# A change to a kernel

A Trainium2 kernel in raw Bass. Each change is traced through the code before it is run; then its result is given, and at the end why.

## The reference

~~~python
import numpy as np
import jax
import jax.numpy as jnp
def _softmax(x, axis=-1):
    return jax.nn.softmax(x, axis=axis)
def _gelu(x):
    return jax.nn.gelu(x, approximate=True)
def _silu(x):
    return jax.nn.silu(x)
def _sigmoid(x):
    return jax.nn.sigmoid(x)
def _layernorm(x, axis=-1, eps=1e-05):
    m = jnp.mean(x, axis=axis, keepdims=True)
    v = jnp.var(x, axis=axis, keepdims=True)
    return (x - m) / jnp.sqrt(v + eps)
def _scatter_add(tgt, idx, src, axis=0):
    return tgt.at[idx].add(src)
def _segment_sum(src, seg, n):
    return jax.ops.segment_sum(src, seg, n)
kernel_name = 'mk_rec_standalone_d1_rec_r8_303928'
def setup_inputs(seed: int=0):
    np.random.seed(seed)
    _w = jnp.asarray
    def _rec_inputs():
        import jax
        import jax.numpy as jnp
        _rk = jax.random.key(seed)
        r_inputs = -0.000154849 + 1.00019 * jax.random.normal(jax.random.fold_in(_rk, 1), (512, 40, 64), jnp.float32)
        return r_inputs
    r_inputs = _rec_inputs()
    def _L0_rec_setup():
        import jax, jax.numpy as jnp
        import numpy as np
        FIELD_NUM = 40
        EMBED_DIM = 64
        BATCH = 256
        _I, _J = np.triu_indices(FIELD_NUM, k=1)
        PAIR_I = jnp.asarray(_I)
        PAIR_J = jnp.asarray(_J)
        key = jax.random.key(seed)
        k1, k2 = jax.random.split(key)
        inputs = jax.random.normal(k1, (BATCH, FIELD_NUM, EMBED_DIM), dtype=jnp.float32)
        w = jax.random.normal(k2, (EMBED_DIM, EMBED_DIM), dtype=jnp.float32) * (1.0 / EMBED_DIM) ** 0.5
        return {'inputs': inputs, 'w': w}
    _L0_rec_all = _L0_rec_setup()
    _L0_rec_in = {k: v for k, v in _L0_rec_all.items() if k in ('w',)}
    del _L0_rec_all
    return {'r_inputs': r_inputs, 'L0_rec_w': _L0_rec_in['w']}
def reference(r_inputs, L0_rec_w):
    import jax
    import jax.numpy as jnp
    def _L0_rec_ref(inputs, w):
        import jax, jax.numpy as jnp
        import numpy as np
        FIELD_NUM = 40
        EMBED_DIM = 64
        BATCH = 256
        _I, _J = np.triu_indices(FIELD_NUM, k=1)
        PAIR_I = jnp.asarray(_I)
        PAIR_J = jnp.asarray(_J)
        xw = jnp.einsum('bfd,de->bfe', inputs, w)
        p = xw[:, PAIR_I, :] * inputs[:, PAIR_J, :]
        B = inputs.shape[0]
        return p.reshape(B, -1)
    y = _L0_rec_ref(r_inputs, L0_rec_w)
    return y
_drawn_inputs = setup_inputs
def setup_inputs(seed=0):
    import zlib
    import numpy as np
    out = dict(_drawn_inputs(seed))
    spreads = {}
    factors = {}
    for name, (base, spread) in spreads.items():
        noise = np.random.default_rng([zlib.crc32(name.encode()), seed]).standard_normal(out[name].shape)
        drawn = base * np.exp(spread * noise) if base else spread * noise
        out[name] = jnp.asarray(drawn.astype(out[name].dtype))
    for name, factor in factors.items():
        out[name] = (out[name] * factor).astype(out[name].dtype)
    return out
~~~

## The kernel

This version passes the check below.

~~~python
from contextlib import ExitStack
import concourse.bass as bass
from concourse import mybir
F32 = mybir.dt.float32
ALU = mybir.AluOpType
P = 128
BANK = 512
PAIR = 2
GROUP = 8
EARLY_PART = 4
DMA_DONE = 16
LAST_FIELDS = 20
LINE = 256
CHUNK_FIELDS = [2, 3, 4, 4, 5, 9, 14, 4, 5, 6, 8, 15, 4, 5, 6, 8, 16, 4, 5, 6, 8, 15]
SLOTS = 4
def rec_pair_products(nc: bass.Bass, x: bass.AP, w: bass.AP, out: bass.AP):
    batch, fields, dim = x.shape
    tiles = batch // P
    groups = fields // GROUP
    row = fields * dim
    assert batch == tiles * P and fields == groups * GROUP and PAIR * dim == P
    def pair_start(i):
        return i * (fields - 1) - i * (i - 1) // 2
    fields_in_order = [(t, i, t * pair_start(fields - 1) + pair_start(i)) for t in range(tiles) for i in range(fields - 1)]
    assert sum(CHUNK_FIELDS) == len(fields_in_order)
    chunk_firsts = [sum(CHUNK_FIELDS[:c]) for c in range(len(CHUNK_FIELDS))]
    chunks = [fields_in_order[first:first + count] for first, count in zip(chunk_firsts, CHUNK_FIELDS)]
    chunk_start = [chunk[0][2] for chunk in chunks] + [tiles * pair_start(fields - 1)]
    chunk_pairs = [end - start for start, end in zip(chunk_start, chunk_start[1:])]
    slot_pairs = [max(chunk_pairs[s::SLOTS]) for s in range(SLOTS)]
    group_last_chunk = [max(c for c, chunk in enumerate(chunks) for t, i, _ in chunk if t * groups + i // GROUP == n)
                        for n in range(tiles * groups)]
    later_groups = [(t, g) for t in range(tiles) for g in range(groups)][1:]
    x_rows = x.rearrange("(p t) f d -> p (t f d)", t=tiles)
    out_rows = out.rearrange("(p t) c -> p (t c)", t=tiles)
    early = GROUP * dim
    most = tiles * row - LAST_FIELDS * dim
    with ExitStack() as ctx:
        def sbuf(name, shape):
            return ctx.enter_context(nc.sbuf_tensor(name, shape, F32, align_bytes=LINE))
        def psum(name, shape):
            return ctx.enter_context(nc.psum_tensor(name, shape, F32))
        def sem(name):
            return ctx.enter_context(nc.semaphore(name))
        ident = sbuf("ident", [P, P])
        w_twice = sbuf("w_twice", [P, dim])
        x_sb = sbuf("x_sb", [P, tiles * row])
        xw_sb = sbuf("xw_sb", [P, row])
        xT_sb = sbuf("xT_sb", [P, 2, GROUP // PAIR, P])
        xwT_sb = sbuf("xwT_sb", [P, 2, GROUP // PAIR, P])
        products = [sbuf(f"products{s}", [P, slot_pairs[s] * dim]) for s in range(SLOTS)]
        xT_ps = [psum(f"xT_ps{n}", [P, GROUP // PAIR, P]) for n in range(2)]
        xwT_ps = [psum(f"xwT_ps{n}", [P, GROUP // PAIR, P]) for n in range(2)]
        xw_ps = [psum(f"xw_ps{n}", [P, GROUP // PAIR, P]) for n in range(2)]
        first_ps = psum("first_ps", [P, PAIR, BANK])
        ident_zeroed = sem("ident_zeroed")
        ident_ready = sem("ident_ready")
        w_landed = [sem("w_landed0"), sem("w_landed1")]
        x_first_early_landed = sem("x_first_early_landed")
        x_first_late_landed = sem("x_first_late_landed")
        x_second_landed = sem("x_second_landed")
        x_most_landed = sem("x_most_landed")
        x_last_landed = sem("x_last_landed")
        first_turned = sem("first_turned")
        first_turned_copied = sem("first_turned_copied")
        first_projected = sem("first_projected")
        first_ready = sem("first_ready")
        turned = sem("turned")
        turned_copied = sem("turned_copied")
        projected = sem("projected")
        projected_copied = sem("projected_copied")
        turned_back = sem("turned_back")
        xw_ready = sem("xw_ready")
        chunk_ready = sem("chunk_ready")
        slot_free = [sem(f"slot_free{s}") for s in range(SLOTS)]
        def sync_program(sp):
            sp.dma_start(x_sb[:, 0:early], x_rows[:, 0:early]).then_inc(x_first_early_landed, DMA_DONE)
            sp.dma_start(x_sb[:, early:row], x_rows[:, early:row]).then_inc(x_first_late_landed, DMA_DONE)
            sp.dma_start(x_sb[:, row:2 * row], x_rows[:, row:2 * row]).then_inc(x_second_landed, DMA_DONE)
            sp.dma_start(x_sb[:, 2 * row:most], x_rows[:, 2 * row:most]).then_inc(x_most_landed, DMA_DONE)
            sp.dma_start(x_sb[:, most:tiles * row], x_rows[:, most:tiles * row]).then_inc(x_last_landed, DMA_DONE)
            sp.wait_ge(x_most_landed, DMA_DONE)
            for c, pairs in enumerate(chunk_pairs):
                slot = c % SLOTS
                sp.wait_ge(chunk_ready, c + 1)
                sp.dma_start(out_rows[:, chunk_start[c] * dim:chunk_start[c + 1] * dim],
                             products[slot][:, 0:pairs * dim]).then_inc(slot_free[slot], DMA_DONE)
            for slot in range(SLOTS):
                sp.wait_ge(slot_free[slot], DMA_DONE * len(chunks[slot::SLOTS]))
        def gpsimd_program(pool):
            nc.gpsimd.memset(ident[:, :], 0.0).then_inc(ident_zeroed, 1)
            pool.wait_ge(ident_zeroed, 1)
            nc.gpsimd.affine_select(out=ident[:, :], in_=ident[:, :], compare_op=ALU.not_equal, fill=1.0, base=0,
                                    pattern=[[-1, P]], channel_multiplier=1).then_inc(ident_ready, 1)
        def tensor_program(pe):
            def turn_first_part(part):
                for k in range(EARLY_PART // PAIR):
                    at = (part * EARLY_PART + k * PAIR) * dim
                    last = nc.tensor.transpose(xT_ps[part][:, k, :], x_sb[:, at:at + P], ident[:, :])
                last.then_inc(first_turned, 1)
            def project_first_side(part, side):
                d_rows = slice(side * dim, (side + 1) * dim)
                for pair in range(EARLY_PART // PAIR):
                    last = nc.tensor.matmul(first_ps[:, side, pair * dim:(pair + 1) * dim],
                                            xT_sb[d_rows, part, pair, :], w_twice[d_rows, :], start=True, stop=True)
                last.then_inc(first_projected, 1)
            def first_group():
                turn_first_part(0)
                turn_first_part(1)
                pe.wait_ge(first_turned_copied, 1)
                for side, landed in enumerate(w_landed):
                    pe.wait_ge(landed, DMA_DONE)
                    project_first_side(0, side)
                pe.wait_ge(first_turned_copied, 2)
                for side in range(PAIR):
                    pe.wait_ge(first_ready, side + 1)
                    project_first_side(1, side)
            def turn(n):
                t, g = later_groups[n]
                for k in range(GROUP // PAIR):
                    at = t * row + (g * GROUP + k * PAIR) * dim
                    last = nc.tensor.transpose(xT_ps[n % 2][:, k, :], x_sb[:, at:at + P], ident[:, :])
                last.then_inc(turned, 1)
            def project(n):
                pe.wait_ge(turned_copied, n + 1)
                for side in range(PAIR):
                    d_rows = slice(side * dim, (side + 1) * dim)
                    last = nc.tensor.matmul(xwT_ps[n % 2][d_rows, :, :], w_twice[d_rows, :], xT_sb[d_rows, n % 2, :, :],
                                            start=True, stop=True)
                last.then_inc(projected, 1)
            def turn_back(n):
                pe.wait_ge(projected_copied, n + 1)
                for k in range(GROUP // PAIR):
                    last = nc.tensor.transpose(xw_ps[n % 2][:, k, :], xwT_sb[:, n % 2, k, :], ident[:, :])
                last.then_inc(turned_back, 1)
            def x_of_group(n):
                if n == 0:
                    pe.wait_ge(x_first_late_landed, DMA_DONE)
                elif later_groups[n] == (1, 0):
                    pe.wait_ge(x_second_landed, DMA_DONE)
                elif later_groups[n] == (2, 0):
                    pe.wait_ge(x_most_landed, DMA_DONE)
                    pe.wait_ge(x_last_landed, DMA_DONE)
            pe.wait_ge(ident_ready, 1)
            pe.wait_ge(x_first_early_landed, DMA_DONE)
            first_group()
            x_of_group(0)
            turn(0)
            for n in range(len(later_groups)):
                if n + 1 < len(later_groups):
                    x_of_group(n + 1)
                    turn(n + 1)
                project(n)
                if n > 0:
                    turn_back(n - 1)
            turn_back(len(later_groups) - 1)
        def scalar_program(act):
            def copy_first_turned(part):
                act.wait_ge(first_turned, part + 1)
                nc.scalar.copy(xT_sb[:, part, 0:EARLY_PART // PAIR, :],
                               xT_ps[part][:, 0:EARLY_PART // PAIR, :]).then_inc(first_turned_copied, 1)
            def copy_first_projected(part, side):
                act.wait_ge(first_projected, part * PAIR + side + 1)
                nc.scalar.copy(
                    xw_sb[:, part * EARLY_PART * dim:(part + 1) * EARLY_PART * dim].rearrange(
                        "p (pair side e) -> p side pair e", side=PAIR, e=dim)[:, side, :, :],
                    first_ps[:, side, 0:EARLY_PART // PAIR * dim].rearrange("p (pair e) -> p pair e", e=dim)
                ).then_inc(first_ready, 1)
            def copy_turned(n):
                act.wait_ge(turned, n + 1)
                nc.scalar.copy(xT_sb[:, n % 2, :, :], xT_ps[n % 2][:, :, :]).then_inc(turned_copied, 1)
            def copy_projected(n):
                act.wait_ge(projected, n + 1)
                nc.scalar.copy(xwT_sb[:, n % 2, :, :], xwT_ps[n % 2][:, :, :]).then_inc(projected_copied, 1)
            def copy_back(n):
                t, g = later_groups[n]
                act.wait_ge(turned_back, n + 1)
                if t > 0:
                    act.wait_ge(chunk_ready, group_last_chunk[(t - 1) * groups + g] + 1)
                nc.scalar.copy(xw_sb[:, g * GROUP * dim:(g + 1) * GROUP * dim].rearrange("p (k c) -> p k c", c=P),
                               xw_ps[n % 2][:, :, :]).then_inc(xw_ready, 1)
            for h, landed in enumerate(w_landed):
                act.dma_start(w_twice[h * dim:(h + 1) * dim, :], w).then_inc(landed, DMA_DONE)
            copy_first_turned(0)
            copy_first_turned(1)
            for part in range(GROUP // EARLY_PART):
                for side in range(PAIR):
                    copy_first_projected(part, side)
            copy_turned(0)
            for n in range(len(later_groups)):
                if n + 1 < len(later_groups):
                    copy_turned(n + 1)
                copy_projected(n)
                if n > 0:
                    copy_back(n - 1)
            copy_back(len(later_groups) - 1)
        def vector_program(dve):
            dve.wait_ge(x_first_early_landed, DMA_DONE)
            dve.wait_ge(x_first_late_landed, DMA_DONE)
            for c, chunk in enumerate(chunks):
                slot = c % SLOTS
                if c >= SLOTS:
                    dve.wait_ge(slot_free[slot], DMA_DONE * (c // SLOTS))
                for t, i, start in chunk:
                    if t == 0 and i < PAIR:
                        dve.wait_ge(first_ready, i + 1)
                    elif t == 0 and i == EARLY_PART:
                        dve.wait_ge(first_ready, PAIR * PAIR)
                    elif (t > 0 or i > 0) and i % GROUP == 0:
                        dve.wait_ge(xw_ready, t * groups + i // GROUP)
                    later = fields - 1 - i
                    at = (start - chunk_start[c]) * dim
                    x_at = t * row + (i + 1) * dim
                    last = nc.vector.tensor_tensor(
                        products[slot][:, at:at + later * dim].rearrange("p (j e) -> p j e", e=dim),
                        xw_sb[:, i * dim:(i + 1) * dim].unsqueeze(1).to_broadcast([P, later, dim]),
                        x_sb[:, x_at:x_at + later * dim].rearrange("p (j e) -> p j e", e=dim), ALU.mult)
                last.then_inc(chunk_ready, 1)
        sync_program(nc.sync)
        gpsimd_program(nc.gpsimd)
        tensor_program(nc.tensor)
        scalar_program(nc.scalar)
        vector_program(nc.vector)
def kernel(r_inputs, L0_rec_w):
    import numpy as np
    import concourse.bacc as bacc
    from concourse.bass_utils import run_bass_kernel_spmd
    batch, fields, dim = r_inputs.shape
    arrays = {
        "x_dram": np.ascontiguousarray(r_inputs),
        "w_dram": np.ascontiguousarray(L0_rec_w),
    }
    nc = bacc.Bacc("TRN2", target_bir_lowering=False, num_devices=1, dynamic_dma_scratch_size=1024)
    ins = [nc.dram_tensor(name, a.shape, F32, kind="ExternalInput").ap() for name, a in arrays.items()]
    out_shape = (batch, fields * (fields - 1) // 2 * dim)
    out = nc.dram_tensor("out_dram", out_shape, F32, kind="ExternalOutput").ap()
    rec_pair_products(nc, *ins, out)
    return run_bass_kernel_spmd(nc, [arrays], core_ids=[0]).results[0]["out_dram"]
~~~

## The check

Each version is built for the chip and then run in the instruction-level simulator with its race detector on. The run must end, and the outputs must be finite and agree with the reference within bounds. A version can fail by a data race, a semaphore race, a deadlock, NaN or inf, wrong values, a read of memory that it has not written, or a refusal by the build. The simulator fills memory that was never written with NaN and refuses most reads of bytes that still belong to an earlier tile. The race detector takes semaphore waits and drains, with what follows from them, as order. Queue order serves between TensorE's matmuls and transposes, except in the row-tile case below; on another engine it does not order a compute instruction's write after an earlier compute instruction's read, whatever the distance. It also counts as data races, when nothing orders them, two engines on one PSUM bank and 32-partition quadrant, reads included; two matmuls from different row tiles of one tiling mode into one bank and quadrant; and two Pool instructions in which different Q7 cores both read or both write the same 16 partitions, the cores being counted from each operand's start partition. A wait on an engine's compute instruction covers its earlier compute instructions. Most reads of SBUF or PSUM bytes last written under another tensor's name are refused, padding included.

## Change 1, to the kernel above

~~~diff
--- before.py
+++ after.py
@@ -8,6 +8,7 @@
 PAIR = 2
 GROUP = 8
 EARLY_PART = 4
+LOOPED_GROUPS = 16
 DMA_DONE = 16
 LAST_FIELDS = 20
 LINE = 256
@@ -48,6 +49,7 @@
         xw_sb = sbuf("xw_sb", [P, row])
         xT_sb = sbuf("xT_sb", [P, 2, GROUP // PAIR, P])
         xwT_sb = sbuf("xwT_sb", [P, 2, GROUP // PAIR, P])
+        x_stage = [sbuf(f"x_stage{n}", [P, GROUP * dim]) for n in range(2)]
         products = [sbuf(f"products{s}", [P, slot_pairs[s] * dim]) for s in range(SLOTS)]
         xT_ps = [psum(f"xT_ps{n}", [P, GROUP // PAIR, P]) for n in range(2)]
         xwT_ps = [psum(f"xwT_ps{n}", [P, GROUP // PAIR, P]) for n in range(2)]
@@ -115,45 +117,42 @@
                 for side in range(PAIR):
                     pe.wait_ge(first_ready, side + 1)
                     project_first_side(1, side)
-            def turn(n):
-                t, g = later_groups[n]
+            def turn(side, x_group):
                 for k in range(GROUP // PAIR):
-                    at = t * row + (g * GROUP + k * PAIR) * dim
-                    last = nc.tensor.transpose(xT_ps[n % 2][:, k, :], x_sb[:, at:at + P], ident[:, :])
+                    last = nc.tensor.transpose(xT_ps[side][:, k, :], x_group[:, k * P:(k + 1) * P], ident[:, :])
                 last.then_inc(turned, 1)
-            def project(n):
-                pe.wait_ge(turned_copied, n + 1)
-                for side in range(PAIR):
-                    d_rows = slice(side * dim, (side + 1) * dim)
-                    last = nc.tensor.matmul(xwT_ps[n % 2][d_rows, :, :], w_twice[d_rows, :], xT_sb[d_rows, n % 2, :, :],
+            def project(side, copied):
+                pe.wait_ge(turned_copied, copied)
+                for half in range(PAIR):
+                    d_rows = slice(half * dim, (half + 1) * dim)
+                    last = nc.tensor.matmul(xwT_ps[side][d_rows, :, :], w_twice[d_rows, :], xT_sb[d_rows, side, :, :],
                                             start=True, stop=True)
                 last.then_inc(projected, 1)
-            def turn_back(n):
-                pe.wait_ge(projected_copied, n + 1)
+            def turn_back(side, copied):
+                pe.wait_ge(projected_copied, copied)
                 for k in range(GROUP // PAIR):
-                    last = nc.tensor.transpose(xw_ps[n % 2][:, k, :], xwT_sb[:, n % 2, k, :], ident[:, :])
+                    last = nc.tensor.transpose(xw_ps[side][:, k, :], xwT_sb[:, side, k, :], ident[:, :])
                 last.then_inc(turned_back, 1)
-            def x_of_group(n):
-                if n == 0:
-                    pe.wait_ge(x_first_late_landed, DMA_DONE)
-                elif later_groups[n] == (1, 0):
-                    pe.wait_ge(x_second_landed, DMA_DONE)
-                elif later_groups[n] == (2, 0):
-                    pe.wait_ge(x_most_landed, DMA_DONE)
-                    pe.wait_ge(x_last_landed, DMA_DONE)
             pe.wait_ge(ident_ready, 1)
             pe.wait_ge(x_first_early_landed, DMA_DONE)
             first_group()
-            x_of_group(0)
-            turn(0)
-            for n in range(len(later_groups)):
-                if n + 1 < len(later_groups):
-                    x_of_group(n + 1)
-                    turn(n + 1)
-                project(n)
-                if n > 0:
-                    turn_back(n - 1)
-            turn_back(len(later_groups) - 1)
+            pe.wait_ge(x_first_late_landed, DMA_DONE)
+            turn(0, x_sb[:, GROUP * dim:2 * GROUP * dim])
+            project(0, 1)
+            turn(1, x_stage[1])
+            with pe.Fori(1, LOOPED_GROUPS + 1, 2) as n:
+                project(1, n + 1)
+                turn(0, x_stage[0])
+                turn_back(0, n)
+                project(0, n + 2)
+                turn(1, x_stage[1])
+                turn_back(1, n + 1)
+            for m in range(LOOPED_GROUPS + 1, len(later_groups)):
+                project(m % 2, m + 1)
+                if m + 1 < len(later_groups):
+                    turn((m + 1) % 2, x_stage[(m + 1) % 2])
+                turn_back((m - 1) % 2, m)
+            turn_back((len(later_groups) - 1) % 2, len(later_groups))
         def scalar_program(act):
             def copy_first_turned(part):
                 act.wait_ge(first_turned, part + 1)
@@ -166,6 +165,16 @@
                         "p (pair side e) -> p side pair e", side=PAIR, e=dim)[:, side, :, :],
                     first_ps[:, side, 0:EARLY_PART // PAIR * dim].rearrange("p (pair e) -> p pair e", e=dim)
                 ).then_inc(first_ready, 1)
+            def x_of_group(n):
+                if later_groups[n] == (1, 0):
+                    act.wait_ge(x_second_landed, DMA_DONE)
+                elif later_groups[n] == (2, 0):
+                    act.wait_ge(x_most_landed, DMA_DONE)
+                    act.wait_ge(x_last_landed, DMA_DONE)
+            def stage(n):
+                t, g = later_groups[n]
+                at = t * row + g * GROUP * dim
+                nc.scalar.copy(x_stage[n % 2][:, :], x_sb[:, at:at + GROUP * dim])
             def copy_turned(n):
                 act.wait_ge(turned, n + 1)
                 nc.scalar.copy(xT_sb[:, n % 2, :, :], xT_ps[n % 2][:, :, :]).then_inc(turned_copied, 1)
@@ -186,8 +195,12 @@
             for part in range(GROUP // EARLY_PART):
                 for side in range(PAIR):
                     copy_first_projected(part, side)
+            stage(1)
             copy_turned(0)
             for n in range(len(later_groups)):
+                if n + 2 < len(later_groups):
+                    x_of_group(n + 2)
+                    stage(n + 2)
                 if n + 1 < len(later_groups):
                     copy_turned(n + 1)
                 copy_projected(n)
~~~

### Trace

1. The diff, in order.
 - Adds `LOOPED_GROUPS = 16`.
 - Adds `x_stage[0..1]`, each [128, 512] F32 in SBUF.
 - PE: `turn` takes a side and an `x_group`, `project` and `turn_back` take a side and a count; `x_of_group` leaves PE; one `x_first_late_landed` wait stays; trips go into `pe.Fori(1, 17, 2)` plus a Python tail. Semaphores in these three functions: `turned`, `turned_copied`, `projected`, `projected_copied`, `turned_back`.
 - ACT: new `x_of_group` without its n == 0 arm, and new `stage(n)`, a copy from `x_sb` to `x_stage[n % 2]` with no increment.
 - ACT order: `stage(1)` before `copy_turned(0)`; `stage(n + 2)` before `copy_turned(n + 1)`.

2. Space. Sizes: tiles = 4, groups = 5, row = 2560. Chunk pairs are 77, 108, 130, 114, 120, 153, 155, 142, 155, 153, 148, 144, 146, 160, 159, 156, 159, 146, 160, 159, 156, 120, which sum to 3120 = 4·780. Slot maxima are 159, 160, 160, 159, that is 638 pairs of 256 B = 163328 B. Adding x_sb 40960, xw_sb 10240, xT_sb 4096, xwT_sb 4096, ident 512 and w_twice 256 gives 223488 B. The stages add 4096, for 227584 B. With 1024 B of DMA scratch the total is 228608 B against 229376 B. All sizes are multiples of 256, so alignment adds nothing between them; 768 B remain, provided nothing else is reserved. Tight, but the printed numbers fit.

3. Does the PE order cover all 19 later groups (n = 0..18)? Before the loop: turn 0, project 0, turn 1. Trip n = 1: project 1 (`turned_copied` 2), turn 2, turn_back 0 (`projected_copied` 1), project 2 (3), turn 3, turn_back 1 (2). Middle trip n = 7: project 7 (8), turn 8, turn_back 6 (7), project 8 (9), turn 9, turn_back 7 (8). Last trip n = 15: project 15, turn 16, turn_back 14, project 16, turn 17, turn_back 15. Tail m = 17: project 17 (18), turn 18, turn_back 16 (17). Tail m = 18: project 18 (19), turn_back 17 (18). Finally turn_back 18 (19). Sides match the parity of every group, and each appears once.

4. Could ACT and PE wait on each other? ACT trip n runs stage n+2, copy_turned n+1 (`turned` n+2), copy_projected n (`projected` n+1), copy_back n-1 (`turned_back` n). PE needs `turned_copied` n+1 for project n, which ACT gave in trip n-1 (or before the loop); then turn n+1 and turn_back n-1 follow, the latter needing `projected_copied` n, also from trip n-1. No cycle. The moved DMA waits depend only on SP's initial issues.

5. Is `x_stage` written before PE reads it, given that `stage` has no increment? turn 1 follows `project(0, 1)`, which waits `turned_copied` 1. That comes from copy_turned 0, later than `stage(1)` on ACT, so the wait covers it. For turn 2, `turned_copied` 2 comes from copy_turned 1, issued after `stage(2)`. For turn 18, count 18 comes from copy_turned 17, after `stage(18)`. This direction is ordered.

6. Is a stage overwritten while PE reads it? `stage(3)` rewrites side 1 in ACT trip 1. In trip 0 copy_turned 1 waited `turned` 2, raised by turn 1's last transpose. In general stage n+2 follows the wait `turned` n+1. The same chain passes through PE's earlier wait on `turned_copied`, so the previous stage write on that side is ordered too.

7. PSUM and the other SBUF pairs. turn n+2 overwrites `xT_ps[n % 2]` after project n+1 waited `turned_copied` n+2. Project n+2 follows turn_back n, whose `projected_copied` n+1 wait closes the read of `xwT_ps`. turn_back n+2 waits `projected_copied` n+3, and copy_projected n+2 is issued after copy_back n, so `xw_ps` is drained. copy_turned n+1 into `xT_sb` waits turn n+1, which PE issues after project n-1. Copy_projected n+2 follows project n+2, behind turn_back n. All hold.

8. Are the new reads of `x_sb` on ACT ordered after their DMAs? Group 4 = (1, 0): `x_of_group(4)` in trip 2 waits `x_second_landed` before `stage(4)`. Group 9 = (2, 0): trip 7 waits both most and last. DVE reads of later rows follow `xw_ready` 5, 10 and 15, which ACT raises after those waits, so the dependency DVE used to inherit through PE survives.

9. That leaves the first row: `stage(1)`, `stage(2)`, `stage(3)`. `stage(1)` has later_groups[1] = (0, 2), so it reads `x_sb[:, 1024:1536]`. Those columns come from `sp.dma_start(x_sb[:, early:row], ...)`, columns 512..2559, signalled by `x_first_late_landed`. Which ACT waits precede it? `first_turned` 1 and 2, then `first_projected` 1 to 4. Those trace to PE's `first_group`, which runs after `ident_ready`, `x_first_early_landed`, `w_landed`, `first_turned_copied` and `first_ready`. None includes `x_first_late_landed`.

10. Could a later PE wait carry it? PE executes `pe.wait_ge(x_first_late_landed, DMA_DONE)` after `first_group()`, and the first ACT wait downstream of it is `turned` 1 inside `copy_turned(0)`, issued just after `stage(1)`. DVE waits late-landed, but ACT takes no `chunk_ready` wait until copy_back of t > 0. Could the early DMA's completion imply the late one? The late DMA is issued second, and the Trainium skill's DMA page says that only the full semaphore count means all of a DMA's data has landed. So the DMA write and the ACT read are unordered. `stage(2)` and `stage(3)` follow copy_turned 0's wait and are covered.

11. How would it show? If the 1 MiB late transfer has not landed, `stage(1)` would read unwritten bytes; if it has, the values are right. The missing order exists under either timing, so the race detector has the pair on every schedule.

12. Ranking: the unordered DMA write of `x_sb[:, 512:2560]` against ACT's `stage(1)` is certain. An unwritten read depends on timing, and the 768 B space margin and the register-valued waits in `Fori` are lesser risks. The forecast is a data race.

Verdict before the run: it fails with a data race (chance of passing: 4 in 100).

### Result

The version failed with a data race.

~~~text
RaceCondition: Single-core race (core 0)
READ(x_sb) without proper synchronization with prior op WRITE(x_sb) that updates x_first_late_landed to 16, but this READ only waited on x_first_late_landed >= 0. The prior op is SDMA packets on HWDGE queue of SP (qSPDynamicHW) engines 0,1,2,3,4,5,6,7,8,9,10,11,12,13,14,15 (#1 on engine 0).
Prior Instruction I-50 :  SP DMACopy out=[dt.float32@x_sb_set+512:[[10240, 128], [1, 2048]]] in=[dt.float32@x_dram_set+512:[[10240, 128], [1, 2048]]] queue=qSPDynamicHW mode=Copy oob_is_err=True cce_op=AluOpType.bypass single_packet=False ant_dge_precooked=True  update:S[x_first_late_landed]+=16
Current Instruction I-214 : ACT TensorCopy out=[dt.float32@x_stage1_set:[[512, 128], [1, 512]]] in=[dt.float32@x_sb_set+1024:[[10240, 128], [1, 512]]] 
~~~

## Trying a fix

Steps 9 and 10 found this fault. I-214 is `stage(1)`, reading 512 columns of `x_sb` from 1024; I-50 is the late load, 2048 columns from 512. The repair gives ACT a wait on `x_first_late_landed` for 16 before `stage(1)`.

~~~diff
--- before.py
+++ after.py
@@ -196,4 +196,5 @@
                 for side in range(PAIR):
                     copy_first_projected(part, side)
+            act.wait_ge(x_first_late_landed, DMA_DONE)
             stage(1)
             copy_turned(0)
~~~

The full count of 16 now stands on ACT before its first read of the late columns, and `stage(2)` and `stage(3)` follow it. SP issues that load with no wait before it, so the new wait closes no cycle, and it takes no space or increment. The other stage reads, PSUM pairs and parities recount cleanly. What remains is a fault that the early stop hid, most likely in the register-valued waits of the `Fori` loop. Chance of passing: 90 in 100.

The patched version passed the check.

The run confirms that ACT's own wait for 16 closes the race and that no further fault in the build or the simulator lay behind it; the patched version was not run on a chip. The patch cures the fault and keeps the whole change. It gives up only the overlap of `stage(1)` with the late load, which the read could not safely have. An arm for group 1 in ACT's `x_of_group`, called before `stage(1)`, would serve too.

## Why change 1 failed

The deciding rule is in the Trainium skill's DMA page: only a DMA's full semaphore count means that all its data has landed. Before the change ACT read no `x_sb` at all; PE did, and `x_of_group(0)` waited there before `turn(0)`. The diff moved a read to ACT without that wait. A chip could therefore copy bytes not yet landed and give wrong products (not run).

The trace in hindsight. Steps 9 and 10 decided it, and the message names the pair that they derived. The open doubts of step 12 about space and the register-valued waits in `Fori` are settled for the build and the simulator: the patched version keeps `x_stage` and the loop, and passes. Step 11's unwritten read on late landing was not shown by any run.

To carry over. When a read of DMA-loaded bytes moves to another engine, list that engine's own waits before its first such read, since the wait left on the old engine protects another engine only through a semaphore raised after it.
